# A change to a kernel

A Trainium2 kernel in raw Bass. Each change is traced through the code before it is run; then its result is given, and at the end why.

## The inputs

The reference program's inputs, by name, type and shape:

~~~text
x: float32 [16, 128, 256]
ctx_1024: float32 [16, 128, 256]
mask_1x1xSxS2_ik0: int32 [1, 1, 128, 128]
mask_BxS2_bk0: bool [16, 128]
L0_xattn_wq_w: float32 [256, 256]
L0_xattn_wq_b: float32 [256]
L0_xattn_wk_w: float32 [256, 256]
L0_xattn_wk_b: float32 [256]
L0_xattn_wv_w: float32 [256, 256]
L0_xattn_wv_b: float32 [256]
L0_xattn_out_w: float32 [256, 256]
L0_xattn_out_b: float32 [256]
L0_ffn_w_gate: float32 [8, 256]
L0_ffn_w1: float32 [8, 256, 128]
L0_ffn_w2: float32 [8, 128, 256]
L0_ffn_w3: float32 [8, 256, 128]
L0_ffn_sw1: float32 [256, 256]
L0_ffn_sw2: float32 [256, 256]
L0_ffn_sw3: float32 [256, 256]
L0_ffn_expert_bias: float32 [8]
L1_ffn_router_kernel_DE: float32 [256, 8]
L1_ffn_kernel_gating_EDF: float32 [8, 256, 512]
L1_ffn_kernel_up_EDF: float32 [8, 256, 512]
L1_ffn_kernel_down_EFD: float32 [8, 512, 256]
L2_xattn_Wq: float32 [256, 256]
L2_xattn_bq: float32 [256]
L2_xattn_Wk: float32 [256, 256]
L2_xattn_bk: float32 [256]
L2_xattn_Wv: float32 [256, 256]
L2_xattn_bv: float32 [256]
L2_xattn_Wo: float32 [256, 256]
L2_xattn_bo: float32 [256]
L2_ffn_kernel: float32 [256, 256]
L2_ffn_bias: float32 [256]
L2_ffn_a: float32 [256, 16]
L2_ffn_b: float32 [16, 256]
L3_xattn_Wk1: float32 [256, 256]
L3_xattn_Wq1: float32 [256, 256]
L3_xattn_Wv1: float32 [256, 256]
L3_xattn_Wk2: float32 [256, 256]
L3_xattn_Wq2: float32 [256, 256]
L3_xattn_Wv2: float32 [256, 256]
L3_xattn_W1: float32 [256, 256]
L3_xattn_b1: float32 [256]
L3_xattn_W2: float32 [256, 256]
L3_xattn_b2: float32 [256]
L3_xattn_gamma: float32 [256]
L3_xattn_beta: float32 [256]
L3_ffn_gate_w: float32 [8, 256]
L3_ffn_w1: float32 [8, 1024, 256]
L3_ffn_w2: float32 [8, 256, 1024]
L3_ffn_w3: float32 [8, 1024, 256]
~~~

## The kernel

This version passes the check below. Parts that the changes do not touch are left out, as marked.

~~~python
from contextlib import ExitStack
import concourse.bass as bass
from concourse import mybir
P = 128
TILES = 16
T = 4
GROUPS = TILES // T
STREAMS = 2
TS = T // STREAMS
FIRST = TILES - T
D = 256
KC = D // P
H = 16
HD = D // H
E = 8
# ... lines 16 to 19 left out
MOE_TILES = 2 * NTOK // SLOT + E - 1
SPARE = E * REGION
HID0 = 128
# ... lines 23 to 25 left out
HIDS = {1: 512, 3: 1024}
# ... lines 27 to 35 left out
AX = mybir.AxisListType.X
RMAX = bass.bass_isa.ReduceOp.max
ds = bass.ds
# ... lines 39 to 45 left out
class BankPlan:
    def __init__(self):
        self.done = [0] * 8
        self.ring = 0
        self.acc = 0
# ... lines 51 to 68 left out
        plan = {key: (b, base, per[b], k) for key, (b, base, k) in table.items()}
# ... lines 70 to 72 left out
def job(plan, key, turn):
    b, base, per, k = plan[key]
    return b, turn * per + (base + k + 1)
# ... lines 76 to 93 stand in the diff
    pre = bp.phase([("wab", 0), ("wab", 1), ("bo",)], 1)
    k1 = [("cT", 0), ("cT", 1), ("kT", 0), ("kT", 1)] + [("v", t) for t in range(T)]
    k1 += [("xT0", 0), ("xT0", 1), ("qT", 0), ("qT", 1)]
# ... lines 97 to 122 left out
    at, mid = k1.index(("xT1", 0)), k1.index(("up", 2))
# ... lines 124 to 128 left out
    jr = bp.phase([("ow",)] + [("gu", t) for t in range(T)] + [("hs",)], GROUPS)
# ... lines 130 to 174 left out
    at = k3.index(("xT7", 0))
# ... lines 176 to 179 left out
    with ctx:
        def sb(name, shape, dt=F32):
            return ctx.enter_context(nc.sbuf_tensor(name, shape, dt))
        sems = {}
        def sem(name):
            if name not in sems:
                sems[name] = ctx.enter_context(nc.semaphore(name))
            return sems[name]
        bank = [ctx.enter_context(nc.psum_tensor(f"bank{b}", [P, 512], F32)) for b in range(8)]
        bank_full = [sem(f"bank_full{b}") for b in range(8)]
        bank_empty = [sem(f"bank_empty{b}") for b in range(8)]
        xs_dram = nc.dram_tensor("expert_rows_in", ((SPARE + 1) * SLOT, D), F32, kind="Internal").ap()
        ys_dram = nc.dram_tensor("expert_rows_out", ((SPARE + 1) * SLOT, D), F32, kind="Internal").ap()
        X = sb("x_stream", [P, TILES * D])
# ... lines 194 to 203 left out
        causal16 = sb("causal16", [P, H, H])
# ... lines 205 to 218 left out
        BIG = sb("work", [P, 12288])
        KB, SB = 3, 4
        kEO = BIG[:, 0:2048].rearrange("p (c a n) -> p c a n", c=KC, a=2)
        SBIAS = BIG[:, 2048:3072].bitcast(BF16).rearrange("p (r c a k) -> p r c a k", r=4, c=KC, a=2)
        SC = BIG[:, 3072:3072 + 1024 * SB].rearrange("p (b h k) -> p b h k", b=SB, h=8)
        PT = BIG[:, 7168:7168 + 1024 * KB].rearrange("p (b h q) -> p b h q", b=KB, h=8)
        ZERO = sb("zero", [P, D])
# ... lines 226 to 231 stand in the diff
        CKM = sb("k_bias_by_parity", [P, KC, 2])
        LGA = sb("router0_logits", [P, TILES * E])
        cT = sb("ctx_cols", [P, KC, T * P])
# ... lines 235 to 242 left out
        SPAN = sb("span", [P, H, P])
        PRD = [PRDA[:, :], SPAN[:, 8:16, :].rearrange("p h k -> p (h k)")]
        NQ = SPAN[:, 0:8, :].rearrange("p h k -> p (h k)").rearrange("p (t n) -> p t n", t=T)
        EXTRA = sb("extra", [P, 3072])
# ... lines 247 to 252 left out
        MX16 = sb("row_max16", [P, T * H])
        RC16 = sb("row_rec16", [P, T * H])
# ... lines 255 to 257 left out
        SRC = sb("source_row", [P, TILES * 2 * E])
        WV = sb("choice_weight", [P, TILES * 2])
# ... lines 260 to 293 left out
        OHS = BIG[:, 2176:2688].rearrange("p (a n) -> p a n", a=2 * T)
        OWS = BIG[:, 2688:3200].rearrange("p (t n) -> p t n", t=T)
        OWT = BIG[:, 3200:3712].rearrange("p (t n) -> p t n", t=T)
        GT = BIG[:, 3712:4224]
        SGR = BIG[:, 4224:5248].rearrange("p (t k n) -> p t k n", t=T, k=2)
        HR = BIG[:, 5248:6272].rearrange("p (a n) -> p a n", a=2 * T)
        HS = BIG[:, 6272:6336]
        EO = BIG[:, 6336:6592]
# ... lines 302 to 327 left out
        def per_tile(ps, n=D):
# ... lines 329 to 339 left out
        xg = lambda g, t: X[:, ds((T * g + t) * D, D)]
        xgroup = lambda g: X[:, ds(g * T * D, T * D)].rearrange("p (t n) -> p t n", t=T)
        def bc(ap, n):
            return ap.unsqueeze(len(ap.shape)).to_broadcast(list(ap.shape) + [n])
        def rep(ap, n, at=1):
            s = list(ap.shape)
            return ap.unsqueeze(at).to_broadcast(s[:at] + [n] + s[at:])
# ... lines 347 to 358 left out
        def score_products(tt, dst, t, k):
            nk = PAIRBLK[k]
            q = NQ[:, t, :].rearrange("p (h d) -> p h d", h=H)
            kv = CG2[:, t, :].rearrange("p (k d) -> p k d", k=H)
# ... lines 363 to 369 stand in the diff
        def _(sp):
            def load_x(g, name):
                sp.dma_start(xgroup(g), x_in[ds(g * T, T), :, :].rearrange("t p n -> p t n")).then_inc(sem(name), 16)
            load_x(0, "x0_loaded")
            for dst, src in consts:
                sp.dma_start(dst, src).then_inc(sem("const_loaded"), 16)
# ... lines 376 to 382 stand in the diff
                load_x(g, "x_loaded")
            sp.wait_ge(sem("zero_set"), 1)
            for i in range(zrows.shape[0]):
                sp.dma_start(zrows[i, :, :].rearrange("p (r d) -> p r d", d=D), rep(ZERO[:, :], ZCHUNK)).then_inc(sem("lists_zeroed"), 16)
            def ctx_loads():
                b, n = job(j1, ("cT", 1), 0)
                sp.wait_ge(bank_full[b], n + 1)
                sp.dma_start(CG[:, :, :], ctx_in[T:2 * T, :, :].rearrange("t p n -> p t n")).then_inc(sem("ctx_loaded"), 16)
                with sp.Fori(1, GROUPS - 1) as g:
# ... lines 392 to 404 stand in the diff
                    sp.dma_start(yrows[i, :, :].rearrange("p (r d) -> p r d", d=D), rep(ZERO[:, :], ZCHUNK)).then_inc(sem("results_zeroed"), 16)
            def experts(layer):
                wsrc = ins[f"moe{layer}"]
# ... lines 408 to 410 left out
                def load_up(u, j):
                    e = sp.value_load(tile_e[0:1, ds(j, 1)], min_val=0, max_val=E - 1)
                    sp.dma_start(WB[u][:, 0:split], wsrc[ds(e, 1), :, 0:split].rearrange("a p n -> p (a n)")).then_inc(sem(f"up_loaded{u}"), 16)
                def load_down(u, j):
                    e = sp.value_load(tile_e[0:1, ds(j, 1)], min_val=0, max_val=E - 1)
                    sp.dma_start(WB[u][:, split:width], wsrc[ds(e, 1), :, split:width].rearrange("a p n -> p (a n)")).then_inc(sem(f"down_loaded{u}"), 16)
                def load_rows(u, j):
                    r = sp.value_load(tile_r[0:1, ds(j, 1)], min_val=0, max_val=SPARE)
                    sp.dma_start(XS[:, u, :], xs_dram[ds(r * SLOT, SLOT), :]).then_inc(sem(f"rows_loaded{u}"), 16)
# ... lines 420 to 423 left out
                def store(plan, turn, u, j, i):
# ... lines 425 to 431 left out
                    sp.dma_start(ys_dram[ds(r * SLOT, SLOT), :], YS[:, u, :]).then_inc(sem(f"y_stored{u}"), 16)
                first, start, loop, end = (moe[layer][kind][1] for kind in ("first", "start", "loop", "end"))
# ... lines 434 to 453 left out
                sp.wait_ge(sem("rows_sent"), 16 * 2 * TILES * (1 if layer == 1 else 2))
# ... lines 455 to 460 left out
                if layer == 1:
                    sp.sem_inc(sem("norm_rows_free"), 1)
                    for dst, src in w3loads:
                        sp.dma_start(dst, src).then_inc(sem("w3_loaded"), 16)
                    sp.dma_start(CG[:, :, :], ctx_in[0:T, :, :].rearrange("t p n -> p t n")).then_inc(sem("ctx_loaded"), 16)
# ... lines 466 to 477 left out
            sp.dma_start(CG[:, :, :], ctx_in[T:2 * T, :, :].rearrange("t p n -> p t n")).then_inc(sem("ctx_loaded"), 16)
            with sp.Fori(0, GROUPS - 2) as i:
                b, n = job(j3, ("cT", 1), i)
                sp.wait_ge(bank_full[b], n + 1)
                sp.dma_start(CG[:, :, :], ctx_in[ds((i + 2) * T, T), :, :].rearrange("t p n -> p t n")).then_inc(sem("ctx_loaded"), 16)
# ... lines 483 to 488 left out
            with sp.Fori(0, GROUPS) as g:
                sp.wait_ge(sem("x_final"), PRIMED + g + 1)
                sp.dma_start(out[ds(g * T, T), :, :].rearrange("t p n -> p t n"), xgroup(g)).then_inc(sem("out_stored"), 16)
            sp.wait_ge(sem("out_stored"), 16 * GROUPS)
        @block.tensor
        def _(pe):
# ... lines 495 to 508 left out
            def cols(plan, g, name, w, src):
                for m in range(KC):
                    ps, b = fill(plan, g, (name, m))
                    for c in range(KC):
                        last = mm(ps[:, :], w[:, c, m * P:(m + 1) * P], src[:, c, :], c == 0, c == KC - 1)
                    last.then_inc(bank_full[b], 1)
# ... lines 515 to 534 left out
            def list_ranks(plan, g, turn):
# ... lines 536 to 538 left out
                    for s in range(t + 1):
                        mm(ps[:, t * E:(t + 1) * E], tri[:, :] if s == t else ones[:, :], SEL[:, s, :], s == 0, s == t)
                for s in range(T):
# ... lines 542 to 548 stand in the diff
                logits(plan, turn, "lg1", Wr[1], kT)
            def phase1(plan, turn, g, prev):
                pe.wait_ge(sem("ctx_loaded"), 16 * (g + 1))
# ... lines 552 to 556 left out
                pe.wait_ge(sem("normed"), 2 * g + 1)
# ... lines 558 to 564 left out
                for a, i in att_order:
                    t, j, u, w = i // 2, i % 2, i % KB, i % SB
                    if a == "s":
# ... lines 568 to 570 left out
                        for m in range(KC):
                            for x in range(2):
                                rows = slice(32 * (2 * j + x), 32 * (2 * j + x) + 32)
# ... lines 574 to 610 left out
                pe.wait_ge(sem("normed"), 2 * g + 2)
# ... lines 612 to 638 left out
            def routed_start():
                pe.wait_ge(sem("choices_counted"), 1)
                ps, b = fill(jr0, 0, ("cnt",))
                mm(ps[:, 0:E], ones[:, :], SEL[:, 0, :]).then_inc(bank_full[b], 1)
                pe.wait_ge(sem("first_rows_spread"), 2)
                ps, b = fill(jr0, 0, ("gt",))
                for e in range(E):
                    for c in range(KC):
                        last = mm(ps[:, 0:256], XE[:, c, P * e:P * e + P], W13[:, c, 256 * e:256 * e + 256],
                                  e == 0 and c == 0, e == E - 1 and c == KC - 1)
                last.then_inc(bank_full[b], 1)
                ready(jr0, 0, ("gt",))
            def routed(g):
                pe.wait_ge(sem("pairs_built"), g + 1)
                ps, b = fill(jr, g, ("ow",))
                for t in range(T):
                    last = pe.transpose(ps[:, t * P:(t + 1) * P], OWS[:, t, :], ident[:, :])
                last.then_inc(bank_full[b], 1)
                ready(jr, g, ("ow",))
                for t in range(T):
                    ps, b = fill(jr, g, ("gu", t))
                    mm(ps[:, :], OWT[:, t, :], GT).then_inc(bank_full[b], 1)
                ps, b = fill(jr, g, ("hs",))
                for t in range(T):
                    ready(jr, g, ("gu", t))
                    for k in range(2):
                        last = mm(ps[:, 0:64], HR[:, 2 * t + k, :], OHS[:, 2 * t + k, :], t == 0 and k == 0, t == T - 1 and k == 1)
                last.then_inc(bank_full[b], 1)
            def routed_end():
                ready(jr, GROUPS - 1, ("hs",))
                ps, b = fill(jr1, 0, ("dn",))
                for e in range(E):
                    last = mm(ps[0:E, 0:D], HS[:, E * e:E * e + E], W2[:, e, :], e == 0, e == E - 1)
                last.then_inc(bank_full[b], 1)
# ... lines 673 to 721 left out
            def phase3(plan, turn, g, following, front_only=False):
# ... lines 723 to 854 left out
            def all_experts(layer):
                first, start, loop = (moe[layer][kind][1] for kind in ("first", "start", "loop"))
# ... lines 857 to 870 left out
        def _(act):
            fulls = Waits(act)
            def full(plan, g, key):
                b = fulls.at_least(bank_full, plan, key, g, 1)
                return bank[b], b
            def copy_cols(plan, g, name, dst, bias=None):
                for m in range(KC):
                    ps, b = full(plan, g, (name, m))
                    if bias is None:
                        act.activation(dst[:, m, :], ps[:, :], ACT.Copy).then_inc(bank_empty[b], 1)
                    else:
                        act.activation(dst[:, m, :], ps[:, :], ACT.Identity, bias=col_bias[:, bias, m:m + 1]).then_inc(bank_empty[b], 1)
            def phase1(plan, turn, g, prev):
# ... lines 884 to 889 left out
                for t in range(T):
                    ps, b = full(plan, turn, ("v", t))
                    act.activation(V0[:, t, :, 0:HD], ps[:, 0:D].rearrange("p (h d) -> p h d", h=H), ACT.Copy).then_inc(bank_empty[b], 1)
                copy_cols(plan, turn, "xT0", xT)
                copy_cols(plan, turn, "qT", qT, CQ0)
                for n in range(UNITS + 4):
# ... lines 896 to 898 left out
                    if n < UNITS:
                        u = n % SB
                        act.wait_ge(sem("maxima"), UNITS * g + (n + 1))
                        for x in range(2):
                            ps, b = full(plan, turn, ("s", n, x))
                            for h in range(4 * x, 4 * x + 4):
                                last = act.activation(SC[:, u, h, :], ps[:, (h % 4) * P:(h % 4 + 1) * P], ACT.Exp, bias=MX[:, 32 + 8 * u + h:33 + 8 * u + h])
                            last.then_inc(bank_empty[b], 1)
                    if 2 <= n < UNITS + 2:
                        i = n - 2
                        for x in range(2):
# ... lines 910 to 916 stand in the diff
                copy_cols(plan, turn, "xT1", xT)
                if prev is not None:
                    router_exps(prev)
# ... lines 920 to 930 left out
                act.activation(LGA[:, ds(g * T * E, T * E)], ps[:, 0:T * E], ACT.Copy).then_inc(bank_empty[b], 1)
            def router0_exp():
                act.wait_ge(sem("router0_in"), 1)
                act.activation(R0(0), R0(0), ACT.Exp).then_inc(sem("logits_exp"), 1)
            def routed(g):
                ps, b = full(jr, g, ("ow",))
                act.activation(OWT, ps[:, :].rearrange("p (t n) -> p t n", t=T), ACT.Copy).then_inc(bank_empty[b], 1)
# ... lines 938 to 946 stand in the diff
                act.wait_ge(sem("router_in"), 2 * turn + 2)
                act.activation(small[:, 8, 0:T], small[:, 8, 0:T], ACT.Exp).then_inc(sem("router_exp"), 1)
# ... lines 949 to 961 left out
            def phase3(plan, turn, g, following, front_only=False):
                def copy(name, u, dst):
                    ps, b = full(plan, turn, (name, u))
                    act.activation(dst, per_chunk(ps), ACT.Copy).then_inc(bank_empty[b], 1)
# ... lines 966 to 970 left out
                def exps(i, u):
                    act.wait_ge(sem(f"shifted_s{u}"), 3 * g + (i + 1))
                    act.activation(tiles(SC2, u), tiles(SC2, u), ACT.Exp).then_inc(sem(f"probs_s{u}"), 1)
# ... lines 974 to 1018 left out
            act.wait_ge(sem("const_loaded"), 16 * len(consts))
            phase1(j1, 0, 0, None)
# ... lines 1021 to 1029 stand in the diff
                experts(layer, 0, "start", 0)
                with act.Fori(0, LOOPS - 1) as n:
                    experts(layer, n + 1, "loop", n)
                experts(layer, LOOPS, "end", 0)
# ... lines 1034 to 1040 left out
        def _(dve):
            step = [0, 0, 0]
            turn_of = [0]
            def d(ins):
                ins.then_inc(sem("dve_step"), 1)
                step[2] += 1
                return ins
            def settle(but=0):
                dve.wait_ge(sem("dve_step"), turn_of[0] * step[1] + (step[0] + step[2] - but))
            def alone():
                dve.sem_inc(sem("dve_passed"), 1)
            def enter(turn, per):
                turn_of[0], step[1], step[2] = turn, per, 0
            def leave(turns):
                assert step[2] == step[1], f"steps of a turn: {step[2]}"
                step[0] += step[1] * turns
                turn_of[0], step[1], step[2] = 0, 0, 0
            fulls, empties = Waits(dve), Waits(dve)
            def full(plan, g, key):
                b = fulls.at_least(bank_full, plan, key, g, 1)
                return bank[b], b
            def evacuated(plan, g, key):
                empties.at_least(bank_empty, plan, key, g, 1)
            def tt(o, a, b, op):
                return dve.tensor_tensor(o, a, b, op)
            def norm_stats(src, eps, which=range(T), stream=""):
                lo, hi = which[0], which[-1] + 1
                for t in which:
                    d(dve.bn_stats(ST[:, t, :], src(t)))
                settle()
                alone()
                for t in which:
                    d(dve.bn_aggr(MV[:, t, :], ST[:, t, :]))
                settle()
                dve.tensor_scalar(VE[:, lo:hi], MV[:, lo:hi, 1], eps, None, ALU.add).then_inc(sem("variance" + stream), 1)
            def norm_apply(src, dst, count, last=None, which=range(T), stream=""):
                dve.wait_ge(sem("rstd" + stream), count)
                for t in which:
                    i = dve.tensor_scalar(dst(t), src(t), MV[:, t, 0:1], RS[:, t:t + 1], ALU.subtract, ALU.mult)
                    if t < which[-1] or last is None:
                        d(i)
                    else:
                        i.then_inc(sem(last + stream), 1)
# ... lines 1084 to 1091 left out
            def rank(v, n, lower, o, T=T, cmpa=cmpa, cmpb=cmpb):
# ... lines 1093 to 1101 left out
                settle()
                d(dve.tensor_reduce(o, gt, AX, ALU.add))
                settle()
# ... lines 1105 to 1123 stand in the diff
                        at = 32 + 8 * (i % SB) + 4 * x
                        last = dve.tensor_reduce(MX[:, at:at + 4], ps[:, :].rearrange("p (h k) -> p h k", h=4), AX, ALU.max, negate=True)
                    last.then_inc(sem("maxima"), 1)
                def norm_out(t):
# ... lines 1128 to 1132 left out
                    tt(AO[:, t, :].rearrange("p (h d) -> p h d", h=H), o[:, :, 0:HD], bc(r, HD), ALU.mult).then_inc(bank_empty[b], 1)
# ... lines 1134 to 1149 left out
                for t in range(T):
                    ps, b = full(plan, turn, ("xo", t))
                    tt(xg(g, t), xg(g, t), ps[:, 0:D], ALU.add).then_inc(bank_empty[b], 1)
# ... lines 1153 to 1160 left out
                def add_y(t):
                    ps, b = full(plan, turn, ("acc", "y", t))
                    tt(xg(g, t), xg(g, t), ps[:, 0:D], ALU.add).then_inc(bank_empty[b], 1)
# ... lines 1164 to 1176 left out
            def router0():
# ... lines 1178 to 1182 left out
                tt(R0(0), l, bc(MX[:, 0:TILES], E), ALU.subtract).then_inc(sem("router0_in"), 1)
# ... lines 1184 to 1202 left out
                src = SRC[:, :].rearrange("p (t k e) -> p t k e", t=TILES, k=2)
                for k in range(2):
                    d(dve.tensor_scalar(src[:, :, k, :], R0(8), float(k), None, ALU.is_equal))
                settle()
                chosen = R0CMP[0][:, 0:2 * TILES * E].rearrange("p (t k e) -> p t k e", t=TILES, k=2)
                d(tt(chosen, src, rep(R0(1), 2, 2), ALU.mult))
# ... lines 1209 to 1215 stand in the diff
                d(dve.memset(HS, 0.0))
                d(dve.memset(GT, 0.0))
                d(dve.tensor_reduce(small[:, 0, 0:E], SRC[:, :].rearrange("p (a e) -> p e a", e=E), AX, ALU.add))
                settle()
                dve.tensor_copy(SEL[:, 0, :], small[:, 0, 0:E]).then_inc(sem("choices_counted"), 1)
                for half in range(2):
# ... lines 1222 to 1227 stand in the diff
                count, begin, end = small[:, 1, 0:E], small[:, 2, 0:E], small[:, 3, 0:E]
                before = cmpa[:, 0:E * E].rearrange("p (i j) -> p i j", i=E)
                d(tt(before, lower8[:, :, :], rep(count, E), ALU.mult))
                settle()
                d(dve.tensor_reduce(begin, before, AX, ALU.add))
                settle()
                d(tt(end, begin, count, ALU.add))
                place = bc(FLAT[:, :], E)
                d(tt(flat3(EO), place, rep(begin, 2 * TILES), ALU.is_ge))
                settle()
# ... lines 1238 to 1262 stand in the diff
                evacuated(jr1, 0, ("dn",))
            def score_sum(t, k, part):
                return dve.tensor_reduce(S16[:, t, 4 * k:4 * k + 4, 0:PAIRBLK[k]], part.rearrange("p (h k d) -> p h k d", h=4, d=HD), AX, ALU.add)
# ... lines 1266 to 1276 stand in the diff
                    def multiply(k):
                        settle(1 if k < 2 else 0)
                        d(product(tt, part(k), t, k))
                    def reduce(k, but):
                        settle(but)
                        d(total(t, k, part(k)))
                    for step in (lambda: multiply(0), lambda: multiply(1), lambda: reduce(0, 1), lambda: multiply(2),
# ... lines 1284 to 1331 stand in the diff
            def lists(plan, plan_turn, g, turn, of_probs):
                evacuated(plan, plan_turn, ("lg1",))
                d(dve.tensor_reduce(MX[:, 0:T], sm(2), AX, ALU.max))
                settle()
                tt(sm(1), sm(2), bc(MX[:, 0:T], E), ALU.subtract).then_inc(sem("router_in"), 1)
# ... lines 1337 to 1355 left out
                tt(small[:, 8, 0:T], two[:, :, 1], two[:, :, 0], ALU.subtract).then_inc(sem("router_in"), 1)
# ... lines 1357 to 1419 left out
            def experts(layer, i, kind, turn):
                steps, plan = moe[layer][kind]
                h = HIDS[layer] // P // 2
                first = 0 if layer == 1 else MOE_TILES * (HIDS[1] // P // 2)
                n = 0
                for s in steps:
                    if s[0] == "xsT":
                        rows_out(plan, turn, s[1])
                    elif s[0] == "up":
                        _, u, c = s
                        n += 1
                        ps, b = full(plan, turn, s)
                        dve.wait_ge(sem("silu_slots"), i * (2 * h) + (first + n))
# ... lines 1433 to 1450 left out
            def phase3(plan, turn, g, following, front_only=False):
# ... lines 1452 to 1455 left out
                def shift(u):
# ... lines 1457 to 1459 left out
                    tt(sc, sc, bc(MX[:, TS * u:TS * (u + 1)], P), ALU.subtract).then_inc(sem(f"shifted_s{u}"), 1)
# ... lines 1461 to 1466 left out
                def weighted(u, name, dst):
                    ps, b = full(plan, turn, (name, u))
                    tt(tiles(dst, u), per_tile(ps), bc(RC[:, TS * u:TS * (u + 1)], D), ALU.mult).then_inc(bank_empty[b], 1)
# ... lines 1470 to 1483 left out
                def values_out():
                    for u in streams:
                        ps, b = full(plan, turn, ("v2", u))
                        tt(tiles(V2, u), per_tile(ps), rep(row_bias[:, BV2, :], TS), ALU.add).then_inc(bank_empty[b], 1)
# ... lines 1488 to 1495 left out
                for u in streams:
# ... lines 1497 to 1499 left out
                    dve.scalar_tensor_tensor(half, ps[:, 0:TS * P], float(D) ** -0.5, km, ALU.mult, ALU.mult).then_inc(bank_empty[b], 1)
# ... lines 1501 to 1517 left out
                for u in streams:
                    ps, b = full(plan, turn, ("s3", u))
                    dve.scalar_tensor_tensor(tiles(SC2, u), per_tile(ps, P), float(P) ** -0.5, rep(causal[:, :], TS), ALU.mult, ALU.add).then_inc(bank_empty[b], 1)
# ... lines 1521 to 1532 left out
                for u in streams:
                    ps, b = full(plan, turn, ("s4", u))
                    dve.tensor_scalar(tiles(SC2, u), per_tile(ps, P), float(P) ** -0.5, None, ALU.mult).then_inc(bank_empty[b], 1)
# ... lines 1536 to 1539 left out
                for u in streams:
# ... lines 1541 to 1549 left out
                    tt(tiles(N2, u), tiles(N2, u), rep(row_bias[:, BET, :], TS), ALU.add).then_inc(sem(f"normed_s{u}"), 1)
                for u in streams:
                    ps, b = full(plan, turn, ("h", u))
                    tt(cols_of(hTt, u), per_chunk(ps), bc(col_bias[:, CB1, :], TS * P), ALU.add).then_inc(bank_empty[b], 1)
# ... lines 1554 to 1626 left out
            def straight(body):
                step[1] = 0
                body()
                step[0], step[2] = step[0] + step[2], 0
            straight(lambda: phase1(j1, 0, 0, None))
            with dve.Fori(0, GROUPS - 1) as n:
# ... lines 1633 to 1651 stand in the diff
            straight(quantized_weight)
            straight(lambda: phase3(j3f, 0, 0, None, True))
            with dve.Fori(0, GROUPS - 1) as g:
                enter(g, STEPS["phase3"])
                phase3(j3, g, g, g + 1)
# ... lines 1657 to 1674 left out
        def _(pool):
            def alone():
                pool.sem_inc(sem("pool_passed"), 1)
            def power(count, stream=""):
                pool.wait_ge(sem("variance" + stream), count)
                pool.tensor_tensor(RS[:, :], VE[:, :], neg_half[:, :], ALU.pow).then_inc(sem("rstd" + stream), 1)
            def powers(count):
                for u in range(STREAMS):
                    part = slice(u * TS, (u + 1) * TS)
                    pool.wait_ge(sem(f"variance_s{u}"), count)
                    pool.tensor_tensor(RS[:, part], VE[:, part], neg_half[:, part], ALU.pow).then_inc(sem(f"rstd_s{u}"), 1)
            def x_bias(g):
                pool.wait_ge(sem("normed"), 2 * g + 1)
                alone()
                xx = xgroup(g)
                pool.tensor_tensor(xx, xx, rep(row_bias[:, BO0, :], T), ALU.add).then_inc(sem("x_biased"), 1)
            def x_bias_streams(g, normed, which):
                for u in range(STREAMS):
                    pool.wait_ge(sem(f"normed_s{u}"), normed)
                    alone()
                    xx = xstream(g, u).rearrange("p (t n) -> p t n", t=TS)
                    pool.tensor_tensor(xx, xx, rep(row_bias[:, which, :], TS), ALU.add).then_inc(sem(f"x_biased_s{u}"), 1)
            def scatter(turn, rows):
                pool.wait_ge(sem("slots_found"), turn + 1)
                alone()
                for t in range(T):
                    for k in range(2):
                        pool.indirect_dma_start(out=xs_dram, out_offset=bass.IndirectOffsetOnAxis(ap=IDXG[:, 2 * t + k:2 * t + k + 1], axis=0),
                                                in_=rows[:, t, :], in_offset=None).then_inc(sem("rows_sent"), 16)
            def gather(g, turn, u=0):
                pool.tensor_copy(IDXP[:, u, :], IDX[:, ds(g * 2 * T, 2 * T)]).then_inc(sem("gather_index"), 1)
                pool.wait_ge(sem("gather_index"), turn + 1)
                alone()
                for t in range(T):
                    for k in range(2):
                        pool.indirect_dma_start(out=YA[u][:, 2 * t + k, :], out_offset=None, in_=ys_dram,
                                                in_offset=bass.IndirectOffsetOnAxis(ap=IDXP[:, u, 2 * t + k:2 * t + k + 1], axis=0)).then_inc(sem(f"rows_gathered{u}"), 16)
            def phase1(plan, turn, g, prev, sent=None):
                power(2 * g + 1)
                if prev is not None:
                    power(2 * prev + 1, "_l1")
                    if sent is not None:
                        scatter(sent, NA)
                x_bias(g)
                if prev is not None:
# ... lines 1720 to 1727 stand in the diff
                    powers(7 * g + 1)
                    x_bias_streams(g, 5 * g + 1, BO2)
# ... lines 1730 to 1739 left out
                for u in range(STREAMS):
                    n1 = tiles(N1, u)
                    pool.wait_ge(sem(f"n1_raw_s{u}"), g + 1)
                    pool.tensor_tensor(n1, n1, rep(row_bias[:, GAM, :], TS), ALU.mult).then_inc(sem("n1_scaled"), 1)
                    pool.wait_ge(sem("n1_scaled"), 2 * g + (u + 1))
                    pool.tensor_tensor(n1, n1, rep(row_bias[:, BET, :], TS), ALU.add).then_inc(sem(f"n1_ready_s{u}"), 1)
                powers(7 * g + 5)
                for u in range(STREAMS):
                    pool.wait_ge(sem(f"normed_s{u}"), 5 * g + 4)
                    pool.tensor_tensor(tiles(N2B, u), tiles(N2, u), rep(row_bias[:, BB2, :], TS), ALU.add).then_inc(sem(f"n2_biased_s{u}"), 1)
# ... lines 1750 to 1756 left out
            def k(ins):
                ins.then_inc(c, 1)
# ... lines 1759 to 1800 left out
            pool.affine_select(out=head_of[:, :], in_=head_of[:, :], pattern=[[HD, 8]], compare_op=ALU.is_ge, fill=0.0,
                               base=HD - 1, channel_multiplier=-1).then_inc(sem("masks_built"), 1)
# ... lines 1803 to 1827 left out
def kernel(**inputs):
    import numpy as np
    import concourse.bacc as bacc
    from concourse.bass_utils import run_bass_kernel_spmd
    A = {k: np.asarray(v) for k, v in inputs.items()}
    kc = lambda w: np.ascontiguousarray(w.reshape(w.shape[0] // P, P, w.shape[1]).transpose(1, 0, 2))
# ... lines 1834 to 1839 stand in the diff
        "lora_a": A["L2_ffn_a"].T, "lora_b": A["L2_ffn_b"], "kernel": kc(A["L2_ffn_kernel"]),
        "row_bias": np.concatenate([A[L0 + "wv_b"], A[L0 + "out_b"], A[L2 + "bv"], A[L2 + "bo"], A["L2_ffn_bias"],
                                    A[L3 + "gamma"], A[L3 + "beta"], A[L3 + "b2"]]),
        "col_bias": np.stack([A[n].reshape(KC, P) for n in (L0 + "wq_b", L0 + "wk_b", L2 + "bq", L2 + "bk", L3 + "b1", L0 + "wv_b")]).transpose(2, 0, 1),
# ... lines 1844 to 1856 left out
    def experts(gate, up, down):
        hid = gate.shape[2]
        gu = np.concatenate([gate, up], axis=2).reshape(E, KC, P, 2 * hid).transpose(0, 2, 1, 3).reshape(E, P, -1)
        dn = down.reshape(E, hid // P, P, D).transpose(0, 2, 1, 3).reshape(E, P, -1)
        return np.concatenate([gu, dn], axis=2)
# ... lines 1862 to 1866 left out
    ins = {n: nc.dram_tensor(f"in_{n}", a.shape, mybir.dt.from_np(a.dtype), kind="ExternalInput").ap() for n, a in arrays.items()}
# ... lines 1868 to 1871 left out
~~~

## The check

Each version is built for the chip and then run in the instruction-level simulator with its race detector on. The run must end, and the outputs must be finite and agree with the reference within bounds. A version can fail by a data race, a semaphore race, a deadlock, NaN or inf, wrong values, a read of memory that it has not written, or a refusal by the build. The simulator fills memory that was never written with NaN and refuses most reads of bytes that still belong to an earlier tile.

## Change 1, to the kernel above

~~~diff
--- before.py
+++ after.py
@@ -76,18 +76,21 @@
 class Waits:
     def __init__(self, engine):
         self.engine = engine
-        self.plan = None
+        self.plan = self.turn = None
     def at_least(self, sem, plan, key, turn, more):
         b, n = job(plan, key, turn)
         _, base, _, k = plan[key]
-        if self.plan is not plan:
-            self.plan, self.had = plan, {}
+        both_fixed = isinstance(turn, int) and isinstance(self.turn, int)
+        if self.plan is not plan or not (self.turn == turn if both_fixed else self.turn is turn):
+            self.plan, self.turn, self.had = plan, turn, {}
         if self.had.get(b, -1) < base + k + more:
             self.had[b] = base + k + more
             self.engine.wait_ge(sem[b], n + more)
         return b
 L1_FRONT, L1_STEP, L1_SHIFT = 10, 4, 5
-STEPS = {"phase1": 141, "routed": 1, "layer1": 96, "phase3": 133, "last": 16}
+LATE = range(1, T)
+LAST_SHIFT = 1
+STEPS = {"phase1": 142,  "layer1": 96, "phase3": 133, "last": 16}
 def build(nc, ins, out):
     x_in, ctx_in, mask_qk, mask_bk = ins["x"], ins["ctx"], ins["mask_qk"], ins["mask_bk"]
     bp = BankPlan()
@@ -226,6 +229,7 @@
         NBG = sb("key_penalty", [P, T * P])
         CG = sb("ctx_rows", [P, T, D])
         CG2 = sb("ctx_rows_layer1", [P, T, D])
+        CG2D = sb("ctx_rows_by_dim", [P, T, D])
         NA = sb("norm_rows_layer1", [P, T, D])
         PRDA = sb("products_dve", [P, 4 * H * HD])
         PAR = sb("head_parity", [P, 2])
@@ -363,7 +367,7 @@
             return tt(dst.rearrange("p (h k d) -> p h k d", h=4, d=HD), rep(q[:, 4 * k:4 * k + 4, :], nk, 2), rep(kv[:, 0:nk, :], 4), ALU.mult)
         def value_products(tt, dst, t, k):
             nk = PAIRBLK[k]
-            vt = CG2[:, t, :].rearrange("p (k d) -> p d k", k=H)
+            vt = CG2D[:, t, :].rearrange("p (d k) -> p d k", k=H)
             return tt(dst.rearrange("p (h d k) -> p h d k", h=4, d=HD), rep(S16b[:, t, 4 * k:4 * k + 4, 0:nk], HD, 2), rep(vt[:, :, 0:nk], 4), ALU.mult)
         block = ctx.enter_context(nc.Block())
         @block.sync
@@ -376,7 +380,10 @@
             sp.dma_start(CG[:, :, :], ctx_in[0:T, :, :].rearrange("t p n -> p t n")).then_inc(sem("ctx_loaded"), 16)
             for dst, src in w1loads[:len(W0)]:
                 sp.dma_start(dst, src).then_inc(sem("w0_loaded"), 16)
-            sp.dma_start(CG2[:, :, :], ctx_in[0:T, :, :].rearrange("t p n -> p t n")).then_inc(sem("ctx2_loaded"), 16)
+            def load_ctx2(at):
+                for dst, src in ((CG2, ctx_in), (CG2D, ins["ctx_by_dim"])):
+                    sp.dma_start(dst[:, :, :], src[at, :, :].rearrange("t p n -> p t n")).then_inc(sem("ctx2_loaded"), 16)
+            load_ctx2(slice(0, T))
             for dst, src in w1loads[len(W0):]:
                 sp.dma_start(dst, src).then_inc(sem("w1_loaded"), 16)
             for g in range(1, GROUPS):
@@ -392,13 +399,13 @@
                     b, n = job(jf, ("cT", 1), g)
                     sp.wait_ge(bank_full[b], n)
                     sp.dma_start(CG[:, :, :], ctx_in[ds((g + 1) * T, T), :, :].rearrange("t p n -> p t n")).then_inc(sem("ctx_loaded"), 16)
-                    sp.wait_ge(sem("normed_l1"), 2 * g)
-                    sp.dma_start(CG2[:, :, :], ctx_in[ds(g * T, T), :, :].rearrange("t p n -> p t n")).then_inc(sem("ctx2_loaded"), 16)
+                    sp.wait_ge(sem("normed_l1"), g)
+                    load_ctx2(ds(g * T, T))
                     sp.wait_ge(sem("rows_sent"), 16 * 2 * T * g)
                     sp.sem_inc(sem("norm_rows_free"), 1)
                 last = GROUPS - 1
-                sp.wait_ge(sem("normed_l1"), 2 * last)
-                sp.dma_start(CG2[:, :, :], ctx_in[last * T:GROUPS * T, :, :].rearrange("t p n -> p t n")).then_inc(sem("ctx2_loaded"), 16)
+                sp.wait_ge(sem("normed_l1"), last)
+                load_ctx2(slice(last * T, GROUPS * T))
                 sp.wait_ge(sem("rows_sent"), 16 * 2 * T * last)
                 sp.sem_inc(sem("norm_rows_free"), 1)
                 for i in range(yrows.shape[0]):
@@ -542,7 +549,7 @@
                     last = mm(ps[:, T * E:(T + 1) * E], ones[:, :], SEL[:, s, :], s == 0, s == T - 1)
                 last.then_inc(bank_full[b], 1)
             def layer1_logits(plan, turn, g):
-                pe.wait_ge(sem("normed_l1"), 2 * g + 2)
+                pe.wait_ge(sem("normed_l1"), g + 1)
                 turn_rows(plan, turn, "xT3", NA)
                 ready(plan, turn, ("xT3", 0))
                 ready(plan, turn, ("xT3", 1))
@@ -910,7 +917,7 @@
                             ps, b = full(plan, turn, ("p", i, x))
                             act.activation(PT[:, i % KB, 4 * x:4 * x + 4, :], ps[:, :].rearrange("p (h k) -> p h k", h=4), ACT.Copy).then_inc(bank_empty[b], 1)
                     if n == L1_SHIFT and prev is not None:
-                        exps16(prev)
+                        exps16(prev + 1)
                 copy_cols(plan, turn, "aT", aT)
                 if prev is not None:
                     copy_cols(plan, turn, "xT3", kT)
@@ -938,9 +945,10 @@
                 for t in range(T):
                     ps, b = full(jr, g, ("gu", t))
                     act.activation(SGR[:, t, :, :], ps[:, :].rearrange("p (k n) -> p k n", k=2)[:, :, 0:HID0], ACT.Silu).then_inc(sem("routed_silu"), 1)
-            def exps16(g):
-                act.wait_ge(sem("shifted16"), g + 1)
-                act.activation(EXTRA[:, 1024:2048], EXTRA[:, 1024:2048], ACT.Exp).then_inc(sem("probs16"), 1)
+            def exps16(count, part=range(T)):
+                rows = EXTRA[:, 1024 + 256 * part[0]:1024 + 256 * (part[-1] + 1)]
+                act.wait_ge(sem("shifted16"), count)
+                act.activation(rows, rows, ACT.Exp).then_inc(sem("probs16"), 1)
             def router_exps(turn):
                 act.wait_ge(sem("router_in"), 2 * turn + 1)
                 act.activation(small[:, 1, :], small[:, 1, :], ACT.Exp).then_inc(sem("router_exp"), 1)
@@ -1021,9 +1029,11 @@
             with act.Fori(0, GROUPS - 1) as n:
                 phase1(jf, n, n + 1, n)
             router0_exp()
-            with act.Fori(0, GROUPS) as g:
+            for g in range(GROUPS):
                 routed(g)
-            exps16(GROUPS - 1)
+                if g == LAST_SHIFT:
+                    exps16(GROUPS, LATE)
+            exps16(GROUPS + 1, range(1))
             copy_cols(j2, 0, "xT3", kT)
             router_exps(GROUPS - 1)
             def all_experts(layer):
@@ -1105,19 +1115,8 @@
             sm = lambda i, n=E: small[:, i, 0:T * n].rearrange("p (t e) -> p t e", t=T)
             def phase1(plan, turn, g, prev):
                 norm(lambda t: xg(g, t), lambda t: XN[:, t, :], 1e-5, 2 * g + 1, "normed")
-                pieces = [] if prev is None else layer1_pieces(prev)
-                marks = {p: n + 1 for n, p in enumerate(pieces) if isinstance(p, str)}
-                def some(count):
-                    for _ in range(count):
-                        while pieces and isinstance(pieces[0], str):
-                            pieces.pop(0)
-                        if pieces:
-                            pieces.pop(0)()
-                def until(mark):
-                    while mark in pieces:
-                        p = pieces.pop(0)
-                        if not isinstance(p, str):
-                            p()
+                left = Pieces([] if prev is None else layer1_pieces(prev, 2 * prev + 1, prev + 1) + layer1_rows_out(prev, 2 * prev + 2))
+                some, until = left.some, left.until
                 def maxima(i):
                     for x in range(2):
                         ps, b = full(plan, turn, ("s", i, x))
@@ -1209,7 +1208,7 @@
                 settle()
                 d(dve.tensor_reduce(WV[:, :].rearrange("p (t k) -> p t k", t=TILES), chosen, AX, ALU.add))
                 settle()
-            def routed_start():
+            def routed_start(some):
                 flat3 = lambda ap: ap.rearrange("p (a e) -> p a e", e=E)
                 router0()
                 d(dve.memset(XE, 0.0))
@@ -1222,6 +1221,7 @@
                     i = dve.tensor_copy(XE.rearrange("p c (e n) -> p c e n", n=DIAG)[:, :, :, E * E * half:E * E * half + E],
                                         rep(xT[:, :, 0:E], E, 2))
                     i.then_inc(sem("first_rows_spread"), 1)
+                some(2)
                 ps, b = full(jr0, 0, ("cnt",))
                 dve.tensor_copy(small[:, 1, 0:E], ps[:, 0:E]).then_inc(bank_empty[b], 1)
                 evacuated(jr0, 0, ("cnt",))
@@ -1238,25 +1238,27 @@
                 d(tt(flat3(cmpb[:, :]), place, rep(end, 2 * TILES), ALU.is_lt))
                 settle()
                 d(tt(EO, EO, cmpb[:, :], ALU.mult))
+                some(4)
                 ps, b = full(jr0, 0, ("gt",))
                 d(dve.tensor_copy(GT[0:64, 0:256], ps[0:64, 0:256]))
                 dve.tensor_copy(GT[64:P, 256:512], ps[64:P, 0:256]).then_inc(bank_empty[b], 1)
                 settle()
-            def routed(g):
-                eo = EO[:, ds(g * 2 * T * E, 2 * T * E)].rearrange("p (a e) -> p a e", e=E)
-                src = SRC[:, ds(g * 2 * T * E, 2 * T * E)].rearrange("p (a e) -> p a e", e=E)
+            def routed_pairs(g):
+                at = slice(g * 2 * T * E, (g + 1) * 2 * T * E)
+                eo = EO[:, at].rearrange("p (a e) -> p a e", e=E)
+                src = SRC[:, at].rearrange("p (a e) -> p a e", e=E)
                 d(tt(OHS.rearrange("p a (e s) -> p a e s", e=E), bc(eo, E), rep(src, E, 2), ALU.mult))
                 settle()
-                tt(OWS.rearrange("p t (k n) -> p (t k) n", k=2), OHS, bc(WV[:, ds(g * 2 * T, 2 * T)], E * E), ALU.mult).then_inc(sem("pairs_built"), 1)
-                for t in range(T):
-                    ps, b = full(jr, g, ("gu", t))
-                    dve.wait_ge(sem("routed_silu"), T * g + (t + 1))
-                    tt(HR[:, 2 * t:2 * t + 2, :], ps[:, :].rearrange("p (k n) -> p k n", k=2)[:, :, HID0:2 * HID0],
-                       SGR[:, t, :, :], ALU.mult).then_inc(bank_empty[b], 1)
+                tt(OWS.rearrange("p t (k n) -> p (t k) n", k=2), OHS, bc(WV[:, g * 2 * T:(g + 1) * 2 * T], E * E), ALU.mult).then_inc(sem("pairs_built"), 1)
+            def routed_gate(g, t):
+                ps, b = full(jr, g, ("gu", t))
+                dve.wait_ge(sem("routed_silu"), T * g + (t + 1))
+                tt(HR[:, 2 * t:2 * t + 2, :], ps[:, :].rearrange("p (k n) -> p k n", k=2)[:, :, HID0:2 * HID0],
+                   SGR[:, t, :, :], ALU.mult).then_inc(bank_empty[b], 1)
+            def routed_sum(g):
                 ps, b = full(jr, g, ("hs",))
                 tt(HS, HS, ps[:, 0:64], ALU.add).then_inc(bank_empty[b], 1)
                 evacuated(jr, g, ("hs",))
-                alone()
             def routed_end():
                 ps, b = full(jr1, 0, ("dn",))
                 tt(X[0:E, FIRST * D:(FIRST + 1) * D], X[0:E, FIRST * D:(FIRST + 1) * D], ps[0:E, 0:D], ALU.add).then_inc(bank_empty[b], 1)
@@ -1266,11 +1268,14 @@
             def value_sum(t, k, part):
                 return dve.tensor_reduce(O16[:, t, 64 * k:64 * k + 64].rearrange("p (h d) -> p h d", h=4),
                                          part.rearrange("p (h d k) -> p h d k", h=4, d=HD), AX, ALU.add)
-            def layer1_pieces(g):
+            def layer1_pieces(g, powers, shifts, part=range(T)):
                 rows_t = lambda t: xg(g, t)
-                prob = EXTRA[:, 1024:2048].rearrange("p (a k) -> p a k", k=H)
-                o = EXTRA[:, 2048:3072].rearrange("p (a d) -> p a d", d=HD)
-                x = X[:, ds(g * T * D, T * D)]
+                n, lo = len(part), part[0]
+                cols = lambda at: EXTRA[:, at + 256 * lo:at + 256 * (lo + n)]
+                prob = cols(1024).rearrange("p (a k) -> p a k", k=H)
+                o = cols(2048).rearrange("p (a d) -> p a d", d=HD)
+                x = X[:, ds((g * T + lo) * D, n * D)]
+                head = slice(H * lo, H * (lo + n))
                 pieces = []
                 def own(t, product, total):
                     part = lambda k: PRD[k % 2][:, 0:4 * PAIRBLK[k] * HD]
@@ -1284,48 +1289,64 @@
                                  lambda: reduce(1, 1), lambda: multiply(3), lambda: reduce(2, 1), lambda: reduce(3, 1)):
                         pieces.append(step)
                 def query_stats():
-                    norm_stats(rows_t, 1e-5, stream="_l1")
+                    norm_stats(rows_t, 1e-5, part, "_l1")
                 def query():
-                    norm_apply(rows_t, lambda t: NQ[:, t, :], 2 * g + 1, "normed", stream="_l1")
-                    dve.wait_ge(sem("ctx2_loaded"), 16 * (g + 1))
-                    dve.wait_ge(sem("normed_l1"), 2 * g + 1)
+                    norm_apply(rows_t, lambda t: NQ[:, t, :], powers, None, part, "_l1")
+                    dve.wait_ge(sem("ctx2_loaded"), 32 * (g + 1))
+                    settle()
                 def scale():
                     settle()
-                    sv, sbv = EXTRA[:, 0:1024].rearrange("p (t n) -> p t n", t=T), EXTRA[:, 1024:2048].rearrange("p (t n) -> p t n", t=T)
-                    d(dve.scalar_tensor_tensor(sbv, sv, float(HD) ** -0.5, rep(causal16[:, :, :].rearrange("p h k -> p (h k)"), T), ALU.mult, ALU.add))
+                    sv, sbv = (cols(at).rearrange("p (t n) -> p t n", t=n) for at in (0, 1024))
+                    d(dve.scalar_tensor_tensor(sbv, sv, float(HD) ** -0.5, rep(causal16[:, :, :].rearrange("p h k -> p (h k)"), n), ALU.mult, ALU.add))
                 def largest():
                     settle()
-                    d(dve.tensor_reduce(MX16[:, :], prob, AX, ALU.max))
+                    d(dve.tensor_reduce(MX16[:, head], prob, AX, ALU.max))
                 def shift():
                     settle()
-                    tt(prob, prob, bc(MX16[:, :], H), ALU.subtract).then_inc(sem("shifted16"), 1)
+                    tt(prob, prob, bc(MX16[:, head], H), ALU.subtract).then_inc(sem("shifted16"), 1)
                 def total():
-                    dve.wait_ge(sem("probs16"), g + 1)
-                    d(dve.tensor_reduce(MX16[:, :], prob, AX, ALU.add))
+                    dve.wait_ge(sem("probs16"), shifts)
+                    d(dve.tensor_reduce(MX16[:, head], prob, AX, ALU.add))
                 def inverse():
                     settle()
-                    d(dve.reciprocal(RC16[:, :], MX16[:, :]))
+                    d(dve.reciprocal(RC16[:, head], MX16[:, head]))
                 def divide():
                     settle()
-                    d(tt(o, o, bc(RC16[:, :], HD), ALU.mult))
+                    d(tt(o, o, bc(RC16[:, head], HD), ALU.mult))
                 def add():
                     settle()
-                    d(tt(x, x, EXTRA[:, 2048:3072], ALU.add))
+                    d(tt(x, x, cols(2048), ALU.add))
+                pieces += [query_stats, query]
+                for t in part:
+                    own(t, score_products, score_sum)
+                pieces += [scale, largest, shift, "shifted", total, inverse]
+                for t in part:
+                    own(t, value_products, value_sum)
+                pieces += [divide, add]
+                return pieces
+            def layer1_rows_out(g, powers):
                 def out_stats():
                     settle()
                     alone()
-                    norm_stats(rows_t, 1e-5, stream="_l1")
+                    norm_stats(lambda t: xg(g, t), 1e-5, stream="_l1")
                 def out_rows():
                     dve.wait_ge(sem("norm_rows_free"), g + PRIMED)
-                    norm_apply(rows_t, lambda t: NA[:, t, :], 2 * g + 2, "normed", stream="_l1")
-                pieces += [query_stats, query]
-                for t in range(T):
-                    own(t, score_products, score_sum)
-                pieces += [scale, largest, shift, "shifted", total, inverse]
-                for t in range(T):
-                    own(t, value_products, value_sum)
-                pieces += [divide, add, out_stats, out_rows, "end"]
-                return pieces
+                    norm_apply(lambda t: xg(g, t), lambda t: NA[:, t, :], powers, "normed", stream="_l1")
+                return [out_stats, out_rows, "end"]
+            class Pieces:
+                def __init__(self, pieces):
+                    self.left = list(pieces)
+                def some(self, count):
+                    for _ in range(count):
+                        while self.left and isinstance(self.left[0], str):
+                            self.left.pop(0)
+                        if self.left:
+                            self.left.pop(0)()
+                def until(self, mark):
+                    while mark in self.left:
+                        p = self.left.pop(0)
+                        if not isinstance(p, str):
+                            p()
             def logits_out(plan, turn):
                 ps, b = full(plan, turn, ("lg1",))
                 dve.tensor_copy(sm(2), ps[:, 0:T * E].rearrange("p (t e) -> p t e", t=T)).then_inc(bank_empty[b], 1)
@@ -1633,19 +1654,28 @@
                 enter(n, STEPS["phase1"])
                 phase1(jf, n, n + 1, n)
             leave(GROUPS - 1)
-            straight(routed_start)
-            with dve.Fori(0, GROUPS) as g:
-                enter(g, STEPS["routed"])
-                routed(g)
-            leave(GROUPS)
-            routed_end()
-            def last_layer1():
-                for piece in layer1_pieces(GROUPS - 1):
-                    if not isinstance(piece, str):
-                        piece()
+            def last_rows():
+                last = GROUPS - 1
+                late = Pieces(layer1_pieces(last, 2 * last + 1, GROUPS, LATE))
+                routed_start(late.some)
+                for g in range(GROUPS):
+                    routed_pairs(g)
+                    late.some(5)
+                    for t in range(T):
+                        routed_gate(g, t)
+                        late.some(1)
+                    if g == LAST_SHIFT:
+                        late.until("shifted")
+                    late.some(2)
+                    routed_sum(g)
+                late.some(5)
+                routed_end()
+                late.some(len(late.left))
+                first = Pieces(layer1_pieces(last, 2 * last + 2, GROUPS + 1, range(1)) + layer1_rows_out(last, 2 * last + 3))
+                first.until("end")
                 logits_out(j2, 0)
                 lists(j2, 0, GROUPS - 1, GROUPS - 1, True)
-            straight(last_layer1)
+            straight(last_rows)
             straight(plan_tiles)
             all_experts(1)
             dve.wait_ge(sem("w3_loaded"), 16 * len(w3loads))
@@ -1720,8 +1750,8 @@
                     power(2 * prev + 2, "_l1")
                 power(2 * g + 2)
             def layer1(g):
-                power(2 * g + 1, "_l1")
-                power(2 * g + 2, "_l1")
+                for n in range(3):
+                    power(2 * g + (n + 1), "_l1")
                 scatter(g, NA)
             def phase3(plan, turn, g, following, front_only=False):
                 def front(g):
@@ -1834,6 +1864,7 @@
     L0, L1, L2, L3 = "L0_xattn_", "L1_ffn_", "L2_xattn_", "L3_xattn_"
     arrays = {
         "x": np.roll(A["x"], -T, axis=0), "ctx": np.roll(A["ctx_1024"], -T, axis=0), "mask_qk": A["mask_1x1xSxS2_ik0"].reshape(P, P),
+        "ctx_by_dim": np.roll(A["ctx_1024"], -T, axis=0).reshape(TILES, P, H, HD).transpose(0, 1, 3, 2).reshape(TILES, P, D),
         "mask_bk": np.roll(A["mask_BxS2_bk0"], -T, axis=0).reshape(-1),
         "ebias": A["L0_ffn_expert_bias"],
         "wr0": kc(A["L0_ffn_w_gate"].T), "wr1": kc(A["L1_ffn_router_kernel_DE"]), "wr3": kc(A["L3_ffn_gate_w"].T),
~~~

### Trace

1. Inventory, in diff order.
- `Waits`: remembers `turn`; `had` is cleared when it changes.
- `LATE`, `LAST_SHIFT`; `STEPS["phase1"]` 141 to 142; `"routed"` dropped.
- `CG2D`, new SBUF, 4 KiB per partition; `value_products` reads it.
- SP: `load_ctx2`, two DMAs on `ctx2_loaded`; `normed_l1` gates become `g` and `last`.
- PE: `normed_l1` wait `g + 1`.
- ACT: `exps16(count, part)`; `routed` unrolled; two exp calls for the last group.
- DVE: `Pieces`; `routed` split in three; `layer1_pieces` takes a tile range; `layer1_rows_out`; `last_rows`.
- Pool: `layer1` does three `power` calls.
- Host: `ctx_by_dim` array.

2. `Waits`. Could an unrolled `routed` skip a wait? With `jr` turn 0 then 1, both ints and unequal, `had` is cleared, so `n = turn*per + base + k + 1` is waited again. With a symbolic turn, `self.turn is turn` holds inside one body; a different object only repeats a wait. No wait is lost.

3. `dve_step` count. `query` formerly passed `"normed"` to `norm_apply`, so three of four tiles used `d`. It now passes `None`, and `if t < which[-1] or last is None: d(i)` makes four. That is +1, 142. The old wait on `normed_l1 >= 2g+1` becomes `settle()`, which covers all four NQ writes. `out_rows` still ends on `normed_l1`, three `d`. `leave` asserts 142, which agrees.

4. `normed_l1` now rises once per group: 1, 2, 3 in the loop, 4 in `last_rows`. SP for g=1 waits 1, g=2 waits 2, last waits 3: each follows the previous group's `out_rows`, after all its CG2 and CG2D reads. PE waits g+1, 4 for the last group. Printed users agree; other users, if any, are left out.

5. `ctx2_loaded`. Can one DMA's increments stand in for the other's? Group g's two DMAs add 32 in total, and `query` waits `32 * (g + 1)`: 32, 64, 96, 128. The next pair is issued only after the group's `normed_l1`, so only a full landing of both reaches the count. The Trainium skill's DMA page says an intermediate count does not identify landed bytes; here only the full sum is used.

6. Layout of CG2D. Host: reshape to (TILES, P, H, HD), transpose to (.., HD, H), flatten. The read `"p (d k) -> p d k", k=H` has d outer, k inner; the old view `(k d) -> p d k` yields the same [d][k] values. The slice `vt[:, :, 0:nk]` keeps the shape. The array enters `ins` through the dictionary loop, and `load_ctx2` is the first writer before any read. Growth is 4 KiB; the full total cannot be formed from printed lines.

7. `power` counts on `variance_l1`. Loop: 1..6 for prev 0..2. Last group: `late` waits rstd 2*3+1 = 7, `first` 8, `layer1_rows_out` 9. Pool `layer1(3)` issues 7, 8, 9. For count 7 DVE writes `VE[:, 1:4]` and Pool reads all four columns. Column 0 is an older value, written before; its RS column is not used by LATE. Does Pool overwrite RS under a DVE reader? `variance` is raised only after two `settle()` calls, which cover the earlier `norm_apply` reads through `d`. VE is not rewritten until DVE has passed the `rstd_l1` wait. Ordered.

8. Piece schedule for LATE. `own` gives 8 steps a tile. Scores: 2 + 24 + 3 = 29 pieces to `"shifted"`. `routed_start` runs 2 + 4 = 6; g=0 runs 5+4+2 = 11, total 17; g=1 runs 5+4 = 9, total 26; then `until("shifted")` runs the last three. `shifted16` goes 3 to 4. Next `some(2)` runs `total` and `inverse`; `total` waits `probs16 >= 4`. ACT runs `routed(0)`, `routed(1)`, then `exps16(4, LATE)`. DVE has already waited for all silus of g=1, so ACT reaches the exp without needing `routed_sum(1)`. No cycle.

9. The first tile. `exps16(5, range(1))` stands after ACT's `routed(3)`; DVE raises `shifted16` to 5 after `routed_end`, and `total` waits `probs16 >= 5`. To reach that exp ACT needs nothing of DVE's but work done before `routed_end`. The following `copy_cols(j2, 0, "xT3", kT)` needs `normed_l1 = 4`, later. Ends.

10. Interleaved `settle(but)`. Suppose `reduce(0, 1)` comes with another `d` between it and `multiply(1)`: then the excluded step is the newer one and more is covered. `multiply(0)` uses `settle(1)`; the excluded instruction is for instance `reduce(3)`, which reads PRD[1], or a routed step such as the EO multiply. PRD[0]'s reader `reduce(2)` is covered. `multiply(2)` and `multiply(3)` settle fully. Gate instructions carry no `d` and do not shift counts.

11. Buffers shared by routed and late work. Late writes NQ and PRD (SPAN, PRDA), EXTRA, MX16, RC16, ST, MV, VE, X tiles 13..15. Printed routed buffers OHS to EO lie in BIG; SRC and WV are tiles. Definitions of XE, R0, cmpa, cmpb, S16 and O16 are left out; router0's reads through `chosen` are settled before `some(2)`. With `lo=1, n=3`, `cols(1024)` is EXTRA 1280:2048, the same rows as ACT's `1024 + 256*part[0]`. For range(1) it is 1024:1280, disjoint. `head` is 16:64 or 0:16 of MX16's 64, matching.

12. X. `routed_end` writes `X[0:E, FIRST * D:...]`, FIRST = 12, which is tile 0 of group 3. That is precisely the tile left out of LATE. Is it finished before `first` reads it? `evacuated(jr1, 0, ("dn",))` follows the add and waits for its increment. Late tiles 13..15 do not overlap that write. Whether the earlier `xo` adds are waited for lies in left-out lines of `phase1`; its second norm also reads those rows. `layer1_rows_out` starts with `settle()`, covering both `add` steps.

13. Routed loop itself. Is OHS overwritten at g+1 while PE still reads it? `routed_sum` waits `hs` full and then `evacuated`, so PE's matmuls and the HS add are done before the next `routed_pairs`. HR and HS close the same way; the wait is in program order on DVE. EO is settled at the end of `routed_start` before `routed_pairs(0)`. The removed `alone()` only bumps `dve_passed`, whose waiters, if any, are left out.

14. Operand legality: every new DVE operand starts at partition 0 and none adds a second PSUM input. `late.query` in `routed_start` waits for Pool and SP; SP's last load needs `normed_l1 >= 3` and earlier `rows_sent`, none of which comes from the routed part.

15. Weighing. No printed line breaks. The removed name `marks` could be used in left-out lines, and 4 KiB more SBUF or an unseen alias remains open. The riskiest new access is `total` reading EXTRA amid the routed loop; `dve.wait_ge(sem("probs16"), shifts)` with 4 then 5 closes it. The forecast is a pass.

Verdict before the run: it passes the check (chance of passing: 82 in 100).

### Result

The version passed the check. It also gave the right result on a Trainium2 chip.

## Why change 1 passed

A near version failed with a data race:

~~~text
PsumBankConflict: PSUM bank conflict (core 0): Activation READ(bank2) and the earlier DVE READ(bank2) both use PSUM bank 2, partitions 0-31, and nothing orders them: the earlier instruction is DVE instruction #718 and engine Activation is only synchronized with DVE instructions through #712.
Prior Instruction I-5578 : DVE TensorTensor wait:S[routed_silu]>=1 out=[dt.float32@work_set+5248:[[12288, 128], [1, 256]]] in=[dt.float32@bank2_set+128:[[512, 128], [256, 2], [1, 128]], dt.float32@work_set+4224:[[12288, 128], [1, 256]]] op=AluOpType.mult  update:S[bank_empty2]++1
[cut]
~~~

From that version to this one:

~~~diff
--- before.py
+++ after.py
@@ -77,10 +77,11 @@
     def __init__(self, engine):
         self.engine = engine
-        self.plan = None
+        self.plan = self.turn = None
     def at_least(self, sem, plan, key, turn, more):
         b, n = job(plan, key, turn)
         _, base, _, k = plan[key]
-        if self.plan is not plan:
-            self.plan, self.had = plan, {}
+        both_fixed = isinstance(turn, int) and isinstance(self.turn, int)
+        if self.plan is not plan or not (self.turn == turn if both_fixed else self.turn is turn):
+            self.plan, self.turn, self.had = plan, turn, {}
         if self.had.get(b, -1) < base + k + more:
             self.had[b] = base + k + more
~~~

The rule, from the code: `Waits` may drop a wait only if a wait already made on that engine covers it. `Waits` remembers `base + k + more`, which has no turn in it, while the count really waited for is `n + more`, where `n` from `job` is `turn * per + (base + k + 1)`.

While `routed` stood inside `act.Fori`, its body was emitted once and its wait ran on every trip. The change unrolls it with `for g in range(GROUPS)`. With `had` reset only on a new plan, `("gu", 0)` at g = 1 gives the same bank and the same `base + k + more` as at g = 0, so its `wait_ge` for g = 1 is not emitted. The added `self.turn == turn` test clears `had` at each g.

The near version lacks only these lines. Its message names the DVE gate multiply with `S[routed_silu]>=1`, output at work 5248 (`HR`) and inputs from bank 2 and work 4224 (`SGR`): `routed_gate(0, 0)`. An unordered Activation read of bank 2 follows, likely a g = 1 read in `routed`; the message does not print that instruction. The PSUM page says two engines reading one bank and quadrant at once collide on the chip. The near version on a chip: not run.

The trace in hindsight. Step 2 decided it: clearing `had` when the integer turns differ is exactly what the near version lacks. Recounted: 29 pieces to `"shifted"`, reached as 6 + 11 + 9 and then 3; `ctx2_loaded` 32, 64, 96, 128; powers 7, 8, 9; STEPS 142.

Step 15 put the greatest risk at `probs16`; the near run shows a PSUM read in the unrolled loop as the fragile place. Steps 4, 11, 12, 13 and 15 left doubts on unprinted lines: other `normed_l1` users, aliases, the `xo` adds, `dve_passed` waiters, `marks` and space. For the simulator's build and run the pass settles these; the chip's right result is one observation.

To carry over. When a hardware loop is unrolled into fixed turns, check that any cache which drops repeated waits includes the turn in its key or is cleared when the turn changes.
